# A change to a kernel

A Trainium2 kernel in raw Bass. Each change is traced through the code before it is run; then its result is given, and at the end why.

## The inputs

From the reference program:

~~~python
kernel_name = 'mk_xattn_ffn_d4_seqx_r8_657b22'
~~~

The reference program's inputs, by name, type and shape:

~~~text
x: float32 [4, 512, 128]
ctx_1024: float32 [4, 77, 128]
mask_BxS2_bk0: bool [4, 77]
mask_1x1xSxS2_fk1: float32 [1, 1, 512, 77]
L0_xattn_kv_gate: float32 []
L0_xattn_gamma_media: float32 [128]
L0_xattn_beta_media: float32 [128]
L0_xattn_gamma_lat: float32 [128]
L0_xattn_beta_lat: float32 [128]
L0_xattn_Wq: float32 [128, 512]
L0_xattn_Wk: float32 [128, 512]
L0_xattn_Wv: float32 [128, 512]
L0_xattn_Wout: float32 [512, 128]
L0_ffn_w_gate_w: float32 [128, 8]
L0_ffn_w_gate_b: float32 [8]
L0_ffn_W1: float32 [8, 128, 32]
L0_ffn_b1: float32 [8, 32]
L0_ffn_W2: float32 [8, 32, 128]
L0_ffn_b2: float32 [8, 128]
L1_xattn_Wq: float32 [128, 128]
L1_xattn_bq: float32 [128]
L1_xattn_Wk: float32 [128, 128]
L1_xattn_bk: float32 [128]
L1_xattn_Wv: float32 [128, 128]
L1_xattn_bv: float32 [128]
L1_xattn_Wo: float32 [128, 128]
L1_xattn_bo: float32 [128]
L1_ffn_w12: float32 [8, 256, 128]
L1_ffn_w3: float32 [8, 128, 128]
L1_ffn_shared_w1: float32 [512, 128]
L1_ffn_shared_w2: float32 [512, 128]
L1_ffn_shared_w3: float32 [128, 512]
L1_ffn_router_w: float32 [8, 128]
L1_ffn_expert_bias: float32 [8]
L2_xattn_Wq: float32 [128, 128]
L2_xattn_Wk: float32 [128, 128]
L2_xattn_Wv: float32 [128, 128]
L2_xattn_Wo: float32 [128, 128]
L2_ffn_gate_w: float32 [8, 128]
L2_ffn_gate_b: float32 [8]
L2_ffn_w1: float32 [8, 256, 128]
L2_ffn_b1: float32 [8, 256]
L2_ffn_w3: float32 [8, 256, 128]
L2_ffn_b3: float32 [8, 256]
L2_ffn_w2: float32 [8, 128, 128]
L2_ffn_b2: float32 [8, 128]
L2_ffn_sw1: float32 [256, 128]
L2_ffn_sb1: float32 [256]
L2_ffn_sw3: float32 [256, 128]
L2_ffn_sb3: float32 [256]
L2_ffn_sw2: float32 [128, 128]
L2_ffn_sb2: float32 [128]
L3_xattn_ln_gamma: float32 [128]
L3_xattn_ln_beta: float32 [128]
L3_xattn_w_q: float32 [128, 1024]
L3_xattn_w_kv: float32 [128, 2048]
L3_xattn_w_out: float32 [1024, 128]
L3_xattn_b_out: float32 [128]
L3_xattn_gate: float32 [1]
L3_ffn_router_w: float32 [16, 128]
L3_ffn_router_b: float32 [16]
L3_ffn_expert_w: float32 [16, 128, 128]
~~~

## The kernel

This version passes the check below. Parts that the changes do not touch are left out, as marked.

~~~python
from contextlib import ExitStack
import concourse.bass as bass
from concourse import mybir
ALU = mybir.AluOpType
ACT = mybir.ActivationFunctionType
AX = mybir.AxisListType.X
F32 = mybir.dt.float32
BF16 = mybir.dt.bfloat16
I32 = mybir.dt.int32
B = 4
S = 512
QT = S // 128
D = 128
KC = 77
KA = B * KC
BANK = 512
ROWS = 81
LN_EPS = 1e-5
NEG = -1e9
NEG_INF = -1e30
KEEP = S // 2
BITS = 31
UNROLL = 4
COLS = {}
# ... lines 25 to 29 left out
NCOLS = _at
ROWC = {}
# ... lines 32 to 35 left out
NROWC = _at
FW = {"f0": 8 + 256, "f1": 8 + 1024 + 2048, "f2": 8 + 9 * 512, "f3": 16 + 2048}
FOFF = {"f0": 0, "f1": FW["f0"], "f2": FW["f0"] + FW["f1"], "f3": FW["f0"] + FW["f1"] + FW["f2"]}
NFW = sum(FW.values())
STAGES_PER_BATCH = 3
STAGE = -(-NFW // (B * STAGES_PER_BATCH))
PW = {}
# ... lines 43 to 47 left out
NPW = _at
def build(nc, A, out, STAGES=8):
    with ExitStack() as ctx:
        def sb(name, shape, dt=F32):
            return ctx.enter_context(nc.sbuf_tensor(name, shape, dt))
        def sem(name):
            return ctx.enter_context(nc.semaphore(name))
        def sems(prefix, names):
            return {n: sem(prefix + n) for n in names.split()}
# ... lines 57 to 90 left out
        nm = sb("nm", [128, QT, ROWS + 15], BF16)
        nmT = sb("nmT", [ROWS, S], BF16)
        mx = sb("mx", [128, QT, 16])
        mr1 = sb("mr1", [128, QT, 16])
# ... lines 95 to 100 left out
        ps = ctx.enter_context(nc.psum_tensor("ps", [128, 8 * BANK], F32))
        def bank(i, n=BANK, rows=128, off=0):
            return ps[0:rows, i * BANK + off:i * BANK + off + n]
        def col(name, i=0):
            return cols[:, COLS[name][0] + i:COLS[name][0] + i + 1]
        def rowv(name):
            return rowc[:, ROWC[name][0]:ROWC[name][0] + ROWC[name][1]]
        def pwv(name):
            return pw[:, PW[name][0]:PW[name][0] + PW[name][1]]
# ... lines 110 to 112 left out
        MX = work[:, 2560:3072].bitcast(BF16).rearrange("p (h k) -> p h k", h=2)
# ... lines 114 to 145 left out
        N = sems("n_", "st var ep rstd xn tp xt xh xl st2 var2 ep2 rstd2 xn2")
        R = sems("p_", "gld gp gh gl mp mh ml vp ve vh vc vm")
        ATT = "mxp mx sT ex pl pv rc on"
        Z = sems("z_", "nmc nm nmt nmT atp at op")
        done = sem("done")
        L = [sems(f"a{i}_", ATT + (" res" if i % 2 else "")) for i in range(4)]
# ... lines 152 to 156 left out
        DIM = [64, 8, 8, 64]
        NH = [8, 16, 16, 16]
        WV = [512, 128, 128, 1024]
        GB = [sum(NH[:l]) // 4 for l in range(4)]
        HB = [sum(NH[:l]) for l in range(4)]
        CB = [sum(B * NH[k] * DIM[k] // 128 for k in range(l)) for l in range(4)]
        VB = [sum(B * ((w + 511) // 512) for w in WV[:l]) for l in range(4)]
        SC = [0.125, 8 ** -0.5, 8 ** -0.5, 0.125]
        def norm_of(i, b):
            return {"n": B * i + b, "n2": (B if i == 6 else 0) + b, "b": b, "i": i, "double": i in (0, 6),
                    "gamma": {0: "gamma_lat", 6: "ln_gamma"}.get(i), "beta": {0: "beta_lat", 6: "ln_beta"}.get(i)}
        def batches(eng, i, body):
            with eng.Fori(0, B - 1) as b:
                body(b, norm_of(i, b), norm_of(i, b + 1))
            body(B - 1, norm_of(i, B - 1), None if i in (1, len(order) - 1) else norm_of(i + 1, 0))
# ... lines 172 to 188 left out
        def dve_scale(dve, m, second=False):
            rs, out_, n = (N["rstd2"], N["xn2"], m["n2"]) if second else (N["rstd"], N["xn"], m["n"])
            dve.wait_ge(rs, n + 1)
            if not second and not (isinstance(m["n"], int) and m["n"] == 0):
                dve.wait_ge(N["tp"], m["n"])
            src = xn[:, :, :] if second else x[:, m["b"], :, :]
            for j in range(QT):
                last = nc.vector.tensor_scalar(xn[:, j, :], src[:, j, :], mv[:, j, 0:1], rstd[:, j:j + 1],
                                               ALU.subtract, ALU.mult)
            last.then_inc(out_, 1)
        def dve_norm(dve, m):
            dve_stats(dve, m)
            dve_scale(dve, m)
            if m["double"]:
                dve_stats(dve, m, True)
                dve_scale(dve, m, True)
        def pool_rstd(pool, m, second=False):
            var, ep, rs, n = (N["var2"], N["ep2"], N["rstd2"], m["n2"]) if second else (N["var"], N["ep"], N["rstd"], m["n"])
            pool.wait_ge(var, n + 1)
            nc.gpsimd.tensor_tensor(veps[:], mv[:, :, 1], epst[:], ALU.add).then_inc(ep, 1)
            pool.wait_ge(ep, n + 1)
            nc.gpsimd.tensor_tensor(rstd[:], veps[:], mhalf[:], ALU.pow).then_inc(rs, 1)
        def pool_low(pool, m):
            pool.wait_ge(N["xh"], m["n"] + 1)
            nc.gpsimd.tensor_tensor(xl[:, m["b"], :], xt[:], xh[:, m["b"], :], ALU.subtract).then_inc(N["xl"], 1)
        def pool_norm(pool, m):
            pool_rstd(pool, m)
            if m["double"]:
                pool_rstd(pool, m, True)
            pool_low(pool, m)
        def pe_norm(pe, m):
            pe.wait_ge(N["xn2"] if m["double"] else N["xn"], (m["n2"] if m["double"] else m["n"]) + 1)
            for j in range(QT):
                last = nc.tensor.transpose(bank(7, 128, off=128 * j), xn[:, j, :], identf[:])
            last.then_inc(N["tp"], 1)
        def act_norm(act, m):
            act.wait_ge(N["tp"], m["n"] + 1)
            if not (isinstance(m["n"], int) and m["n"] == 0):
                act.wait_ge(N["xl"], m["n"])
            if m["gamma"]:
                nc.scalar.activation(xt[:], bank(7), ACT.Identity, bias=col(m["beta"]), scale=col(m["gamma"])).then_inc(N["xt"], 1)
            else:
                nc.scalar.activation(xt[:], bank(7), ACT.Copy).then_inc(N["xt"], 1)
            act.wait_ge(N["xt"], m["n"] + 1)
            nc.scalar.activation(xh[:, m["b"], :], xt[:], ACT.Copy).then_inc(N["xh"], 1)
        def keys_parts(l):
            return (ch, cl) if l else (cxh, cxl)
        cxh = sb("cxh", [128, KA], BF16)
        cxl = sb("cxl", [128, KA], BF16)
        def v_steps(l):
            w = NH[l] * DIM[l]
            for b in range(B):
                for c in range(0, w, 512):
                    n = min(512, w - c)
                    hh = n // DIM[l]
                    d1 = DIM[l] + 1
                    o = (b * NH[l] + c // DIM[l]) * d1
                    yield b, c, n, [v[0:KC, o:o + hh * d1].rearrange("p (h d) -> p h d", d=d1)[:, :, 0:DIM[l]] for v in (Vh, Vl)]
        def sp_prep(sp, l):
            if l:
                sp.wait_ge(Z["atp"], CB[l])
            sp.dma_start(gw[0:DIM[l], :, 0:NH[l], :], A[f"g{l}"]).then_inc(R["gld"], 16)
        def pe_prep(pe, l):
            kh, kl = keys_parts(l)
            pe.wait_ge(R["gld"], 16 * (l + 1))
            J = DIM[l]
            if l == 1:
# ... lines 256 to 259 left out
                last.then_inc(m1["up"], 1)
            for g in range(NH[l] // 4):
                if g >= 2:
                    pe.wait_ge(R["gh"], GB[l] + g - 1)
# ... lines 264 to 269 left out
            if l == 0:
                pe.wait_ge(c0["xl"], 1)
            for h in range(NH[l]):
                if h % 4 == 0:
                    pe.wait_ge(R["gh"], GB[l] + h // 4 + 1)
# ... lines 275 to 307 left out
        def act_prep(act, l):
            if l == 1:
                act.wait_ge(m1["up"], 1)
                nc.scalar.activation(uws, bank(7, 32), ACT.Copy, scale=SC[1]).then_inc(m1["us"], 1)
            for g in range(NH[l] // 4):
                act.wait_ge(R["gp"], GB[l] + g + 1)
                o = bank(g % 2)
# ... lines 315 to 320 left out
            if l == 1:
                act.wait_ge(m1["us"], 1)
            for h in range(NH[l]):
                act.wait_ge(R["mp"], HB[l] + h + 1)
                o = bank(2 + h % 2, KA)
# ... lines 326 to 341 left out
            if l != 1:
                act.wait_ge(R["vm"], l + 1)
                for n, (b, c, w, dst) in enumerate(v_steps(l)):
                    act.wait_ge(R["vp"], VB[l] + n + 1)
                    src = bank(5 + n % 2, w, KC).rearrange("p (h d) -> p h d", d=DIM[l])
                    nc.scalar.activation(dst[0], src, ACT.Copy).then_inc(R["vh"], 1)
        def dve_prep(dve, l):
            for g in range(NH[l] // 4):
                dve.wait_ge(R["gh"], GB[l] + g + 1)
                o = Gl[:, 4 * g:4 * g + 4, :].rearrange("p h d -> p (h d)")
                nc.vector.scalar_tensor_tensor(o, bank(g % 2), SC[l], Gh[:, 4 * g:4 * g + 4, :].rearrange("p h d -> p (h d)"),
                                               ALU.mult, ALU.subtract).then_inc(R["gl"], 1)
            for h in range(NH[l]):
                dve.wait_ge(R["mh"], HB[l] + h + 1)
                nc.vector.tensor_tensor(Ml[:, h, :], bank(2 + h % 2, KA), Mh[:, h, :], ALU.subtract).then_inc(R["ml"], 1)
            dve.wait_ge(R["vm"], l + 1)
            for n, (b, c, w, dst) in enumerate(v_steps(l)):
                src = bank(5 + n % 2, w, KC).rearrange("p (h d) -> p h d", d=DIM[l])
                dve.wait_ge(R["vh"], VB[l] - (VB[1 + 1] - VB[1] if l > 1 else 0) + n + 1)
                nc.vector.tensor_tensor(dst[1], src, dst[0], ALU.subtract).then_inc(R["ve"], 1)
        def pool_prep(pool, l):
            if l:
                pool.wait_ge(L[l - 1]["pv"], B * (16 if l > 1 else 8 * 5))
            nc.gpsimd.memset(Vl[:], 0.0)
            nc.gpsimd.memset(Vh[:], 1.0).then_inc(R["vm"], 1)
# ... lines 367 to 383 left out
            vf = full[0][0:KC, :].rearrange("p (h d) -> p h d", d=8)
            vh, vl_ = [v[0:KC, 0:B * 16 * 9].rearrange("p (h d) -> p h d", d=9)[:, :, 0:8] for v in (Vh, Vl)]
            nc.gpsimd.tensor_copy(vh, vf).then_inc(R["vc"], 1)
            pool.wait_ge(R["vc"], 3)
            nc.gpsimd.tensor_tensor(vl_, vf, vh, ALU.subtract).then_inc(R["ve"], B)
            pool.wait_ge(m1["bqf"], 1)
            for b in range(B):
                last = nc.gpsimd.tensor_tensor(bqm[:, b, :, :], bqf[:, b * KC:(b + 1) * KC].unsqueeze(1).to_broadcast([16, 16, KC]),
                                               delta[:, :].unsqueeze(2).to_broadcast([16, 16, KC]), ALU.mult)
            last.then_inc(m1["chain"], 1)
            pool.wait_ge(m1["in_"], 16)
            n = 1
            nc.gpsimd.tensor_scalar(negm, negm, NEG, 1.0, ALU.mult, ALU.mult).then_inc(m1["chain"], 1)
            src = negm
            for i in range(3):
                n += 1
                pool.wait_ge(m1["chain"], n)
                nc.gpsimd.tensor_copy(mpart[i], src).then_inc(m1["chain"], 1)
                if i < 2:
                    n += 1
                    pool.wait_ge(m1["chain"], n)
                    nc.gpsimd.tensor_tensor(mres, src, mpart[i], ALU.subtract).then_inc(m1["chain"], 1)
                    src = mres
        GROUPS = [(0, 6), (6, 6), (12, 4)]
        def vslice(l, b, h):
            d1 = DIM[l] + 1
            return [v[0:KC, bass.ds((b * 16 + h) * d1, d1)] for v in (Vh, Vl)]
        MAX_STEPS = {8: (0, 1), 9: (2, 3), 10: (4, 5), 11: (6, 7), 12: (8,), 13: (9,), 14: (10,), 15: (11,)}
        def pe_max(pe, l, b, j):
            s = L[l]
            q, g = divmod(j, 3)
            h0, n = GROUPS[g]
            if j == 0:
                pe.wait_ge(N["xh"], s["first"] + b + 1)
            if j >= 2:
                pe.wait_ge(s["mx"], b * 12 + j - 1)
            xq = xh[:, b, 128 * q:128 * q + 128]
            o = bank(j % 2, n * KC).rearrange("p (h k) -> p h k", h=n)
            last = nc.tensor.matmul(o, xq, Mh[:, h0:h0 + n, bass.ds(b * KC, KC)], start=True, stop=l != 1)
            if l == 1:
                nc.tensor.matmul(o, ones[0:16, 0:128], bqm[:, b, h0:h0 + n, :], start=False, stop=False)
                for i in range(3):
                    last = nc.tensor.matmul(o, mpart[i][:, 128 * q:128 * q + 128],
                                            identb[0:KC, 0:KC].unsqueeze(1).to_broadcast([KC, n, KC]),
                                            start=False, stop=i == 2)
            last.then_inc(s["mxp"], 1)
        def dve_max(dve, l, b, j):
            s = L[l]
            q, g = divmod(j, 3)
            h0, n = GROUPS[g]
            dve.wait_ge(s["mxp"], b * 12 + j + 1)
            nc.vector.tensor_reduce(mx[:, q, h0:h0 + n], bank(j % 2, n * KC).rearrange("p (h k) -> p h k", h=n),
                                    AX, ALU.max).then_inc(s["mx"], 1)
        def ahead(m, nx):
            return nx is not None and nx["i"] == m["i"]
        def pe_scores(pe, l, b, h):
            s = L[l]
            if h >= 3:
                pe.wait_ge(m1["sm"] if l == 1 else s["ex"], b * 16 + h - 2)
            o = bank(2 + h % 3, S, KC)
            mh, ml = Mh[:, h, bass.ds(b * KC, KC)], Ml[:, h, bass.ds(b * KC, KC)]
            nc.tensor.matmul(o, mh, xh[:, b, :], start=True, stop=False)
            nc.tensor.matmul(o, mh, xl[:, b, :], start=False, stop=False)
            nc.tensor.matmul(o, ml, xh[:, b, :], start=False, stop=False)
            nc.tensor.matmul(o, sel0[:, h:h + 1].to_broadcast([ROWS, KC]), nmT[:], start=False, stop=True).then_inc(s["sT"], 1)
        def pe_begin(pe, l, b):
            pe_shift(pe, L[l], b)
            pe.wait_ge(N["xl"], L[l]["first"] + b + 1)
            for h in range(3):
                pe_scores(pe, l, b, h)
        def pe_attn(pe, l, b, m, nx):
            s = L[l]
            def values(h):
                pe.wait_ge(s["pl"], b * 16 + h + 1)
                d1 = DIM[l] + 1
                vh, vl_ = vslice(l, b, h)
                for q in range(QT):
                    if l == 3:
                        if h >= 2 and q == 0:
                            pe.wait_ge(s["on"], b * 16 + h - 1)
                        o = bank(5 + h % 2, d1, off=q * d1)
                    else:
                        o = bank(5 + q // 2, d1, off=(q % 2) * 16 * d1 + h * d1)
                    ph, pl = Ph[h % 3][0:KC, 128 * q:128 * q + 128], Pl[h % 3][0:KC, 128 * q:128 * q + 128]
                    nc.tensor.matmul(o, ph, vh, start=True, stop=False)
                    nc.tensor.matmul(o, ph, vl_, start=False, stop=False)
                    last = nc.tensor.matmul(o, pl, vh, start=False, stop=True)
                last.then_inc(s["pv"], 1)
            for h in range(16):
                if h < 13:
                    pe_scores(pe, l, b, h + 3)
                if ahead(m, nx):
                    for j in MAX_STEPS.get(h, ()):
                        pe_max(pe, l, nx["b"], j)
                values(h)
                if h == 5 and nx:
                    pe_norm(pe, nx)
            if nx:
                pe.wait_ge(N["xt"], nx["n"] + 1)
            if ahead(m, nx):
                pe.wait_ge(m1["sm"] if l == 1 else s["ex"], b * 16 + 16)
                pe_begin(pe, l, nx["b"])
            pe_out(pe, s, b, NH[l] * DIM[l] // 128, f"wo{l}", 16 if l == 3 else 2)
        def pe_shift(pe, s, b):
            pe.wait_ge(Z["nm"], s["zb"] + b + 1)
            o = bank(0, 256).bitcast(BF16)
            for q in range(QT):
                last = nc.tensor.transpose(o[0:ROWS, 128 * q:128 * q + 128], nm[:, q, 0:ROWS], identb[:])
            last.then_inc(Z["nmt"], 1)
            pe.wait_ge(Z["nmT"], s["zb"] + b + 1)
        def pe_out(pe, s, b, nchunk, wo, n_on):
            pe.wait_ge(s["on"], b * n_on + n_on)
            for c in range(nchunk):
                if c >= 2:
                    pe.wait_ge(Z["at"], s["cb"] + b * nchunk + c - 1)
                for q in range(QT):
                    last = nc.tensor.transpose(bank(c % 2, 128, off=128 * q), attn[:, q, 128 * c:128 * c + 128], identf[:])
                last.then_inc(Z["atp"], 1)
                if c:
                    pe_out_chunk(pe, s, b, c - 1, nchunk, wo)
            pe_out_chunk(pe, s, b, nchunk - 1, nchunk, wo)
        def pe_out_chunk(pe, s, b, c, nchunk, wo):
            pe.wait_ge(Z["at"], s["cb"] + b * nchunk + c + 1)
            for q in range(QT):
                last = nc.tensor.matmul(bank(7, 128, off=128 * q), aT[:, c % 2, 128 * q:128 * q + 128],
                                        pwv(wo)[:, 128 * c:128 * c + 128], start=(c == 0 and q == 0),
                                        stop=(c == nchunk - 1), skip_group_check=True)
            last.then_inc(Z["op"], 1)
        def act_out(act, s, b, nchunk):
            for c in range(nchunk):
                act.wait_ge(Z["atp"], s["cb"] + b * nchunk + c + 1)
                if c >= 2:
                    act.wait_ge(Z["op"], s["cb"] + b * nchunk + c - 1)
                nc.scalar.activation(aT[:, c % 2, :], bank(c % 2), ACT.Copy).then_inc(Z["at"], 1)
        def act_exp(act, s, n0, n, rows, bias=None, src=None):
            src = bank(3 + n % 2, S, rows) if src is None else src
            kw = {} if bias is None else {"bias": bias}
            if n >= 3:
                act.wait_ge(s["pv"], n0 + n - 2)
            nc.scalar.activation(Ph[n % 3][0:rows, :], src, ACT.Exp, **kw)
            if n >= 2:
                act.wait_ge(s["pl"], n0 + n - 1)
            nc.scalar.activation(Pf[n % 2][0:rows, :], src, ACT.Exp, **kw).then_inc(s["ex"], 1)
        def pool_attn(pool, l, b, m, nx):
            for h in range(16):
                pool_parts(pool, L[l], b * 16, h, KC)
                if h == 0 and nx:
                    pool_rstd(pool, nx)
                if h == 2 and nx and nx["double"]:
                    pool_rstd(pool, nx, True)
                if h == 10 and nx:
                    pool_low(pool, nx)
        def pool_parts(pool, s, n0, n, rows):
            pool.wait_ge(s["ex"], n0 + n + 1)
            nc.gpsimd.tensor_tensor(Pl[n % 3][0:rows, :], Pf[n % 2][0:rows, :], Ph[n % 3][0:rows, :],
                                    ALU.subtract).then_inc(s["pl"], 1)
        def act_attn(act, l, b, m, nx):
            s = L[l]
            if l == 1:
                nc.scalar.activation(bqb, bqT[:, b, :], ACT.Copy).then_inc(m1["bqb"], 1)
            if l == 1:
                act.wait_ge(m1["bqb"], b + 1)
            for h in range(16):
                if l == 1:
                    act.wait_ge(m1["sm"], b * 16 + h + 1)
                    act_exp(act, s, b * 16, h, KC, bqb[:, h:h + 1], masked[h % 3])
                else:
                    act.wait_ge(s["sT"], b * 16 + h + 1)
                    act_exp(act, s, b * 16, h, KC, src=bank(2 + h % 3, S, KC))
                if h == 7 and nx:
                    act_norm(act, nx)
            if ahead(m, nx):
                act_shift(act, s, nx["b"])
            act_out(act, s, b, NH[l] * DIM[l] // 128)
        def act_shift(act, s, b):
            act.wait_ge(Z["nmt"], s["zb"] + b + 1)
            nc.scalar.activation(nmT[:], bank(0, 256).bitcast(BF16)[0:ROWS, :], ACT.Copy).then_inc(Z["nmT"], 1)
        def dve_shift(dve, s, b, H, steps):
            dve.wait_ge(s["mx"], b * steps + steps)
            nc.vector.tensor_copy(nm[:, :, 0:H], mx[:, :, 0:H]).then_inc(Z["nmc"], 1)
            dve.wait_ge(Z["nmc"], (s["zb"] + b) * 4 + 1)
            nc.vector.tensor_tensor(mr1[:, :, 0:H], mx[:, :, 0:H], nm[:, :, 0:H], ALU.subtract).then_inc(Z["nmc"], 1)
            dve.wait_ge(Z["nmc"], (s["zb"] + b) * 4 + 2)
            nc.vector.tensor_copy(nm[:, :, 32:32 + H], mr1[:, :, 0:H]).then_inc(Z["nmc"], 1)
            dve.wait_ge(Z["nmc"], (s["zb"] + b) * 4 + 3)
            nc.vector.tensor_tensor(mr2[:, :, 0:H], mr1[:, :, 0:H], nm[:, :, 32:32 + H], ALU.subtract).then_inc(Z["nmc"], 1)
            dve.wait_ge(Z["nmc"], (s["zb"] + b) * 4 + 4)
            nc.vector.tensor_copy(nm[:, :, 64:64 + H], mr2[:, :, 0:H]).then_inc(Z["nm"], 1)
        def dve_attn(dve, l, b, m, nx):
            s = L[l]
            if nx:
                dve_stats(dve, nx)
            if l == 3:
                for h in range(16):
                    if ahead(m, nx):
                        for j in MAX_STEPS.get(h, ()):
                            dve_max(dve, l, nx["b"], j)
                        if h == 15:
                            dve_shift(dve, s, nx["b"], 16, 12)
                    dve_head(dve, s, b, h, 16, 1)
                    if h == 1 and nx:
                        dve_scale(dve, nx)
                        if nx["double"]:
                            dve_stats(dve, nx, True)
                    if h == 3 and nx and nx["double"]:
                        dve_scale(dve, nx, True)
            elif l == 1:
                def add_mask(h):
                    dve.wait_ge(s["sT"], b * 16 + h + 1)
                    if h >= 3:
                        dve.wait_ge(s["ex"], b * 16 + h - 2)
                    nc.vector.tensor_tensor(masked[h % 3], bank(2 + h % 3, S, KC), negm, ALU.add).then_inc(m1["sm"], 1)
                add_mask(0)
                add_mask(1)
                for h in range(16):
                    if h < 14:
                        add_mask(h + 2)
                    if h == 2 and nx:
                        dve_scale(dve, nx)
                    if ahead(m, nx):
                        for j in MAX_STEPS.get(h, ()):
                            dve_max(dve, l, nx["b"], j)
            else:
                if nx:
                    dve_scale(dve, nx)
                    if nx["double"]:
                        dve_stats(dve, nx, True)
                        dve_scale(dve, nx, True)
                if ahead(m, nx):
                    for j in range(3 * QT):
                        dve_max(dve, l, nx["b"], j)
            if l != 3:
                if ahead(m, nx):
                    dve_shift(dve, s, nx["b"], 16, 12)
                dve.wait_ge(s["pv"], b * 16 + 16)
                for i in range(2):
                    o = bank(5 + i, 288).rearrange("p (q h d) -> p q h d", q=2, d=9)
                    nc.vector.reciprocal(rec[:, 2 * i:2 * i + 2, :], o[:, :, :, 8]).then_inc(s["rc"], 1)
                    dve.wait_ge(s["rc"], b * 2 + i + 1)
                    nc.vector.tensor_tensor(attn[:, 2 * i:2 * i + 2, 0:128].rearrange("p q (h d) -> p q h d", d=8),
                                            o[:, :, :, 0:8], rec[:, 2 * i:2 * i + 2, :].unsqueeze(3).to_broadcast([128, 2, 16, 8]),
                                            ALU.mult).then_inc(s["on"], 1)
            n = NH[l] * DIM[l] // 128
            dve.wait_ge(Z["op"], s["cb"] + b * n + n)
            dve_res(dve, l, s, b)
        def dve_head(dve, s, b, h, H, nc_):
            dve.wait_ge(s["pv"], (b * H + h + 1) * nc_)
            o = bank(5 + h % 2, QT * 65).rearrange("p (q d) -> p q d", d=65)
            nc.vector.reciprocal(rec[:, :, h], o[:, :, 64]).then_inc(s["rc"], 1)
            dve.wait_ge(s["rc"], b * H + h + 1)
            nc.vector.tensor_tensor(attn[:, :, 64 * h:64 * h + 64], o[:, :, 0:64],
                                    rec[:, :, h:h + 1].to_broadcast([128, QT, 64]), ALU.mult).then_inc(s["on"], 1)
        def dve_res(dve, l, s, b):
            xb = x[:, b, :, :].rearrange("p q d -> p (q d)")
            if l == 1:
                nc.vector.tensor_tensor(xb, bank(7), xb, ALU.add).then_inc(s["res"], 1)
                dve.wait_ge(s["res"], b + 1)
                nc.vector.tensor_tensor(x[:, b, :, :], x[:, b, :, :], rowv("bo").unsqueeze(1).to_broadcast([128, QT, D]),
                                        ALU.add).then_inc(done, 1)
            elif l == 3:
                nc.vector.scalar_tensor_tensor(xb, bank(7), tg[:, 0:1], xb, ALU.mult, ALU.add).then_inc(s["res"], 1)
# ... lines 645 to 665 left out
        def keys0_at(n):
            return ([0] if n == 11 else []) + [j // 4 + 1 for j in MAX0.get(n, ()) if j % 4 == 1 and j < STEPS0 - 4]
        def pe_keys_max(pe, b, h):
            if h == 0:
                pe.wait_ge(kq["kgh"], b + 1)
            else:
                pe.wait_ge(kmp["xh"], b * 8 + h)
            nc.tensor.matmul(bank(7), Gh[:, h, :], kgh[:, b, :], start=True, stop=True).then_inc(kmp["xp"], 1)
        def act_keys_max(act, b, h):
            act.wait_ge(kmp["xp"], b * 8 + h + 1)
            nc.scalar.activation(MX[:, h % 2, :], bank(7), ACT.Copy).then_inc(kmp["xh"], 1)
        def pe_max0(pe, b, j):
            h, q = divmod(j, 4)
            if q == 0:
                pe.wait_ge(kmp["xh"], b * 8 + h + 1)
            xq = xh[:, b, 128 * q:128 * q + 128]
            nc.tensor.matmul(bank(0), xq, MX[:, h % 2, :], start=True, stop=True)
            o = bank(1, KC)
            nc.tensor.matmul(o, xq, Mh[:, h, bass.ds(b * KC, KC)], start=True, stop=False)
            nc.tensor.matmul(o, ones[0:1, 0:128], negr[:, bass.ds(b * KC, KC)], start=False, stop=True).then_inc(L[0]["mxp"], 1)
        def dve_max0(dve, b, j):
            h, q = divmod(j, 4)
            dve.wait_ge(L[0]["mxp"], b * STEPS0 + j + 1)
            nc.vector.tensor_reduce(mx[:, q, h:h + 1], ps[:, 0:512 + KC], AX, ALU.max).then_inc(L[0]["mx"], 1)
        def pe_first0(pe):
            pe.wait_ge(N["xh"], 1)
            pe_keys_max(pe, 0, 0)
            for j in range(STEPS0):
                if j:
                    pe.wait_ge(L[0]["mx"], j)
                pe_max0(pe, 0, j)
                if j % 4 == 1 and j < STEPS0 - 4:
                    pe_keys_max(pe, 0, j // 4 + 1)
        def pe_attn0(pe, b, m, nx):
            s = L[0]
            def keys(h):
                if h:
                    pe.wait_ge(kmp["ml"], b * 8 + h)
                nc.tensor.matmul(bank(2), Gh[:, h, :], kgh[:, b, :], start=True, stop=False)
                nc.tensor.matmul(bank(2), Gh[:, h, :], kgl[:, b, :], start=False, stop=False)
                nc.tensor.matmul(bank(2), Gl[:, h, :], kgh[:, b, :], start=False, stop=True).then_inc(kmp["mp"], 1)
            def latent_values(c):
                if c >= 2:
                    pe.wait_ge(vl["e"], b * 4 + c - 1)
                nc.tensor.matmul(bank(5 + c % 2), kgf[:, 128 * c:128 * c + 128], pwv("wv0"), start=True, stop=True).then_inc(vl["p"], 1)
            pe.wait_ge(kq["kgl"], b + 1)
            latent_values(0)
            latent_values(1)
            keys(0)
            pe_shift(pe, s, b)
            latent_values(2)
            latent_values(3)
            pe.wait_ge(N["xl"], s["first"] + b + 1)
            def scores(n):
                h, c = divmod(n, 5)
                if n >= 2:
                    pe.wait_ge(s["ex"], b * 40 + n - 1)
                if c == 0:
                    pe.wait_ge(kmp["ml"], b * 8 + h + 1)
                if c < 4:
                    o, w = bank(3 + n % 2), 128
                    mh, ml = MLh[:, h % 2, 128 * c:128 * c + 128], MLl[:, h % 2, 128 * c:128 * c + 128]
                else:
                    o, w = bank(3 + n % 2, S, KC), KC
                    mh, ml = Mh[:, h, bass.ds(b * KC, KC)], Ml[:, h, bass.ds(b * KC, KC)]
                nc.tensor.matmul(o, mh, xh[:, b, :], start=True, stop=False)
                nc.tensor.matmul(o, mh, xl[:, b, :], start=False, stop=False)
                nc.tensor.matmul(o, ml, xh[:, b, :], start=False, stop=False)
                nc.tensor.matmul(o, sel0[:, h:h + 1].to_broadcast([ROWS, w]), nmT[:], start=False, stop=True).then_inc(s["sT"], 1)
            def values(n):
                h, c = divmod(n, 5)
                pe.wait_ge(s["pl"], b * 40 + n + 1)
                if c == 0:
                    if h >= 2:
                        pe.wait_ge(s["on"], b * 8 + h - 1)
                    elif h == 0:
                        pe.wait_ge(vl["e"], b * 4 + 4)
                w = 128 if c < 4 else KC
                for q in range(QT):
                    vh, vlo = ([v[:, c, h, :] for v in (VLh, VLl)] if c < 4 else
                               [v[0:KC, bass.ds((b * 8 + h) * 65, 65)] for v in (Vh, Vl)])
                    o = bank(5 + h % 2, 65, off=65 * q)
                    ph, pl = Ph[n % 3][0:w, 128 * q:128 * q + 128], Pl[n % 3][0:w, 128 * q:128 * q + 128]
                    nc.tensor.matmul(o, ph, vh, start=(c == 0 and q == 0), stop=False, skip_group_check=True)
                    nc.tensor.matmul(o, ph, vlo, start=False, stop=False, skip_group_check=True)
                    last = nc.tensor.matmul(o, pl, vh, start=False, stop=c == 4, skip_group_check=True)
                last.then_inc(s["pv"], 1)
            scores(0)
            scores(1)
            for n in range(UNITS0):
# ... lines 756 to 759 left out
                if n == 7 and nx:
                    pe_norm(pe, nx)
                if ahead(m, nx):
                    if n == 11:
                        pe_keys_max(pe, nx["b"], 0)
# ... lines 765 to 772 left out
            if nx:
                pe.wait_ge(N["xt"], nx["n"] + 1)
            pe_out(pe, s, b, 4, "wo0", 8)
        def act_gate_keys(act, m):
            act.wait_ge(N["xt"], m["n"] + 1)
            nc.scalar.activation(kgf, xt[:], ACT.Copy, scale=col("kv_gate")).then_inc(kq["kg"], 1)
            act.wait_ge(kq["kg"], m["b"] + 1)
            nc.scalar.activation(kgh[:, m["b"], :], kgf, ACT.Copy).then_inc(kq["kgh"], 1)
        def act_first0(act):
            act_gate_keys(act, norm_of(0, 0))
            for h in range(8):
                act_keys_max(act, 0, h)
        def act_attn0(act, b, m, nx):
            s = L[0]
            def keys(h):
                act.wait_ge(kmp["mp"], b * 8 + h + 1)
                nc.scalar.activation(MLh[:, h % 2, :], bank(2), ACT.Copy).then_inc(kmp["mh"], 1)
            def latent_values(c):
                act.wait_ge(vl["p"], b * 4 + c + 1)
                nc.scalar.activation(VLh[:, c, :, 0:64], bank(5 + c % 2).rearrange("p (h d) -> p h d", d=64), ACT.Copy).then_inc(vl["h"], 1)
# ... lines 793 to 800 left out
            for n in range(UNITS0):
# ... lines 802 to 805 left out
                if n == 8 and nx:
                    act_norm(act, nx)
                    if ahead(m, nx):
                        act_gate_keys(act, nx)
                if ahead(m, nx):
                    for h in keys0_at(n - 1):
                        act_keys_max(act, nx["b"], h)
            act_out(act, s, b, 4)
        def dve_attn0(dve, b, m, nx):
            s = L[0]
            def keys(h):
                dve.wait_ge(kmp["mh"], b * 8 + h + 1)
                nc.vector.tensor_tensor(MLl[:, h % 2, :], bank(2), MLh[:, h % 2, :], ALU.subtract).then_inc(kmp["ml"], 1)
            def latent_values(c):
                dve.wait_ge(vl["h"], b * 4 + c + 1)
                nc.vector.tensor_tensor(VLl[:, c, :, 0:64], bank(5 + c % 2).rearrange("p (h d) -> p h d", d=64),
                                        VLh[:, c, :, 0:64], ALU.subtract).then_inc(vl["e"], 1)
# ... lines 823 to 829 left out
            for n in range(UNITS0):
# ... lines 831 to 834 left out
                if n == 4 and nx and nx["double"]:
                    dve_scale(dve, nx, True)
                if ahead(m, nx):
                    for j in MAX0.get(n, ()):
                        dve_max0(dve, nx["b"], j)
# ... lines 840 to 845 left out
            dve_head(dve, s, b, 7, 8, 5)
            if ahead(m, nx):
                dve_shift(dve, s, nx["b"], 8, STEPS0)
            dve.wait_ge(Z["op"], s["cb"] + b * 4 + 4)
            dve_res(dve, 0, s, b)
        def dve_weights(dve, b, k):
            n = b * STAGES_PER_BATCH + k
            dve.wait_ge(fsp["ld"], n * 16 + 16)
            h, l_ = [part[:, bass.ds(n * STAGE, STAGE)] for part in (fh, fl)]
            nc.vector.tensor_copy(h, stage).then_inc(fsp["hi"], 1)
            dve.wait_ge(fsp["hi"], n + 1)
            nc.vector.tensor_tensor(l_, stage, h, ALU.subtract).then_inc(fsp["lo"], 1)
        def pool_attn0(pool, b, m, nx):
            s = L[0]
            for n in range(UNITS0):
                pool_parts(pool, s, b * 40, n, 128 if n % 5 < 4 else KC)
                if n == 0 and nx:
                    pool_rstd(pool, nx)
                if n == 3 and nx and nx["double"]:
                    pool_rstd(pool, nx, True)
                if n == 10 and nx:
                    pool_low(pool, nx)
                    if ahead(m, nx):
                        pool_gate_keys(pool, nx)
        def pool_gate_keys(pool, m):
            pool.wait_ge(kq["kgh"], m["b"] + 1)
            nc.gpsimd.tensor_tensor(kgl[:, m["b"], :], kgf, kgh[:, m["b"], :], ALU.subtract).then_inc(kq["kgl"], 1)
        FN = "c lg sp h "
        F = [sems(f"f{i}_", FN + more) for i, more in enumerate(("lgs g", "yo gt xo aa", "lgs yo gt xo aa t1 t2 bb cc dd ee ff ys m7", "lgs"))]
        for i in range(4):
            L[i].update(first=2 * i * B, first2=B if i == 3 else 0, zb=i * B, cb=CB[i])
            F[i].update(first=(2 * i + 1) * B)
        EN = [8, 8, 8, 16]
        TOP = [2, 2, 2, 6]
# ... lines 880 to 888 left out
        def fw(f, off, n, part=fh):
            return part[:, FOFF[f"f{f}"] + off:FOFF[f"f{f}"] + off + n]
        def pe_router(pe, f, b):
            s = F[f]
            E = EN[f]
            pe.wait_ge(N["xl"], s["first"] + b + 1)
            for q in range(QT):
                o = bank(7, E, off=E * q)
                a, c = xh[:, b, 128 * q:128 * q + 128], xl[:, b, 128 * q:128 * q + 128]
                nc.tensor.matmul(o, a, fw(f, 0, E), start=True, stop=False)
                nc.tensor.matmul(o, a, fw(f, 0, E, fl), start=False, stop=False)
                last = nc.tensor.matmul(o, c, fw(f, 0, E), start=False, stop=True)
            last.then_inc(s["lg"], 1)
        def chainer(eng, sem_, b, per):
            n = [0]
            def link(ins):
                n[0] += 1
                ins.then_inc(sem_, 1)
                eng.wait_ge(sem_, b * per + n[0])
            return link, n
        def dve_rank(dve, link, f, score):
            E = EN[f]
# ... lines 911 to 926 left out
        def dve_logits(dve, link, f, b, bias):
            s = F[f]
            E = EN[f]
            dve.wait_ge(s["lg"], b + 1)
            src = bank(7, QT * E).rearrange("p (q e) -> p q e", e=E)
            if bias:
                link(nc.vector.tensor_tensor(lg[:, :, 0:E], src, rowv(bias).unsqueeze(1).to_broadcast([128, QT, E]), ALU.add))
            else:
                link(nc.vector.tensor_copy(lg[:, :, 0:E], src))
        def dve_softmax(dve, link, f, b):
            s = F[f]
            E = EN[f]
            link(nc.vector.tensor_reduce(rsm[:, :, 0:1], lg[:, :, 0:E], AX, ALU.max))
            link(nc.vector.tensor_tensor(lg[:, :, 0:E], lg[:, :, 0:E], rsm[:, :, 0:1].to_broadcast([128, QT, E]), ALU.subtract))
            nc.vector.memset(rsm[:, :, 3:4], 0.0).then_inc(s["lgs"], 1)
            dve.wait_ge(s["sp"], b + 1)
            link(nc.vector.tensor_reduce(rsm[:, :, 1:2], sc_[:, :, 0:E], AX, ALU.add))
            link(nc.vector.reciprocal(rsm[:, :, 2:3], rsm[:, :, 1:2]))
            link(nc.vector.tensor_tensor(sc_[:, :, 0:E], sc_[:, :, 0:E], rsm[:, :, 2:3].to_broadcast([128, QT, E]), ALU.mult))
        def act_exp_logits(act, f, b):
            s = F[f]
            act.wait_ge(s["lgs"], b + 1)
            nc.scalar.activation(sc_[:, :, 0:EN[f]], lg[:, :, 0:EN[f]], ACT.Exp).then_inc(s["sp"], 1)
# ... lines 950 to 953 left out
        RT = work[0:32, 4096:4608]
# ... lines 955 to 964 left out
            def pe_batch(b, m, nx):
                pe_router(pe, 0, b)
                for g in range(2):
                    o = bank(g)
                    wh, wl = fw(0, 8 + 128 * g, 128), fw(0, 8 + 128 * g, 128, fl)
                    nc.tensor.matmul(o, wh, xh[:, b, :], start=True, stop=False)
                    nc.tensor.matmul(o, wh, xl[:, b, :], start=False, stop=False)
                    nc.tensor.matmul(o, wl, xh[:, b, :], start=False, stop=True).then_inc(s["h"], 1)
                if nx:
                    pe.wait_ge(s["lgs"], b + 1)
                    pe_norm(pe, nx)
# ... lines 976 to 998 left out
        def act_f0(act):
            s = F[0]
            def act_batch(b, m, nx):
                act_exp_logits(act, 0, b)
                for g in range(2):
                    act.wait_ge(s["h"], 2 * b + g + 1)
                    nc.scalar.activation(G0[:, b, g, :], bank(g), ACT.Gelu, bias=col("b1", g)).then_inc(s["g"], 1)
                if nx:
                    act_norm(act, nx)
            batches(act, 1, act_batch)
            if ("a", 1) in order:
                act_prep(act, 1)
        def dve_f0(dve):
            s = F[0]
            def dve_batch(b, m, nx):
                PER = 12
                link, n = chainer(dve, s["c"], b, PER)
                if nx:
                    dve_stats(dve, nx)
                dve_logits(dve, link, 0, b, "w_gate_b")
                dve_softmax(dve, link, 0, b)
                if nx:
                    dve_scale(dve, nx)
                dve_rank(dve, link, 0, sc_[:, :, 0:8])
                link(nc.vector.tensor_tensor(ms[:, b, :, :], sc_[:, :, 0:8], rank[:, :, 0:8], ALU.mult))
                assert n[0] == PER, n[0]
            batches(dve, 1, dve_batch)
            k = [0]
            def lk(ins):
                k[0] += 1
                ins.then_inc(r0["ch"], 1)
                dve.wait_ge(r0["ch"], k[0])
# ... lines 1031 to 1078 left out
        def pe_hidden_free(pe, s, b, U, nprod, k):
            u = (k - 4) // nprod
            if nprod == 2:
                pe.wait_ge(s["aa"], b * U + u + 1)
            elif k % 4 < 2:
                pe.wait_ge(s["gt"], (b * U + u) * 2 + k % 4 + 1)
            else:
                pe.wait_ge(s["t2"], (b * U + u) * 2 + k % 4 - 1)
        def pe_units(pe, f, b, units, nprod, wdown, whid, nx):
            s = F[f]
            U = len(units)
            def hidden(u):
                for i in range(nprod):
                    k = nprod * u + i
                    if k >= 4:
                        pe_hidden_free(pe, s, b, U, nprod, k)
                    wh, wl = whid(u, i, fh), whid(u, i, fl)
                    o = bank(k % 4)
                    nc.tensor.matmul(o, wh, xh[:, b, :], start=True, stop=False)
                    nc.tensor.matmul(o, wh, xl[:, b, :], start=False, stop=False)
                    nc.tensor.matmul(o, wl, xh[:, b, :], start=False, stop=True).then_inc(s["h"], 1)
            def down(u):
                pe.wait_ge(s["aa"], b * U + u + 1)
                if u >= 2:
                    pe.wait_ge(s["ys" if f == 2 else "yo"], b * U + u - 1)
                for q in range(QT):
                    last = nc.tensor.matmul(bank(5 + u % 2, 128, off=128 * q), hb[8 + u % 2][:, 128 * q:128 * q + 128],
                                            wdown(u), start=True, stop=True)
                last.then_inc(s["xo"], 1)
# ... lines 1108 to 1115 left out
        def dve_gated_add(dve, s, b, U, u, g):
            dve.wait_ge(s["xo"], b * U + u + 1)
            if u:
                dve.wait_ge(s["yo"], b * U + u)
            for q in range(QT):
                o = bank(5 + u % 2, 128, off=128 * q)
                xq = x[:, b, q, :]
                if g is None:
                    last = nc.vector.tensor_tensor(xq, o, xq, ALU.add)
                else:
                    last = nc.vector.scalar_tensor_tensor(xq, o, g(q), xq, ALU.mult, ALU.add)
            last.then_inc(s["yo"], 1)
        U1 = [("s", c) for c in range(4)] + [("e", e) for e in range(8)]
        def whid1(u, i, part):
            kind, n = U1[u]
            off = 8 + (512 * i + 128 * n if kind == "s" else 1024 + 256 * n + 128 * i)
            return fw(1, off, 128, part)
        def wdown1(u):
            kind, n = U1[u]
            return pwv("sw3" if kind == "s" else "w3")[:, 128 * n:128 * n + 128]
        def pe_f1(pe):
            def pe_batch(b, m, nx):
                pe_router(pe, 1, b)
                pe_units(pe, 1, b, U1, 2, wdown1, whid1, nx)
            batches(pe, 3, pe_batch)
        def act_f1(act):
            s = F[1]
            U = len(U1)
            def act_batch(b, m, nx):
                act.wait_ge(s["lg"], b + 1)
                nc.scalar.activation(sc_[:, :, 0:8], bank(7, 32).rearrange("p (q e) -> p q e", e=8), ACT.Sigmoid).then_inc(s["sp"], 1)
                for u in range(U):
                    act.wait_ge(s["h"], (b * U + u) * 2 + 1)
                    if u >= 2:
                        act.wait_ge(s["aa"], b * U + u - 1)
                    nc.scalar.activation(hb[u % 2], bank((2 * u) % 4), ACT.Silu).then_inc(s["gt"], 1)
                    if u == 6 and nx:
                        act_norm(act, nx)
            batches(act, 3, act_batch)
        def dve_f1(dve):
            s = F[1]
            U = len(U1)
            def dve_batch(b, m, nx):
                PER = 7
# ... lines 1160 to 1165 left out
                def g_of(u):
                    kind, e = U1[u]
                    return None if kind == "s" else lambda q: gates[:, q, e:e + 1]
# ... lines 1169 to 1188 left out
        both = [hb[7], hb[10]]
        scaled = [P4[:, 2, :], P4[:, 4, :]]
        def whid2(u, i, part):
            return fw(2, 8 + 512 * u + 128 * i, 128, part)
        def wdown2(u):
            return pwv("w2_2")[:, 128 * u:128 * u + 128]
# ... lines 1195 to 1214 left out
                def scale_output(u):
                    act.wait_ge(s["xo"], b * U2 + u + 1)
                    if u >= 2:
                        act.wait_ge(s["yo"], b * U2 + u - 1)
                    for q in range(QT):
                        last = nc.scalar.activation(scaled[u % 2][:, 128 * q:128 * q + 128], bank(5 + u % 2, 128, off=128 * q),
                                                    ACT.Copy, scale=cwx[:, q, u:u + 1])
                    last.then_inc(s["ys"], 1)
# ... lines 1223 to 1242 left out
        def dve_f2(dve):
            s = F[2]
            def dve_batch(b, m, nx):
                PER = 13 + 9
# ... lines 1247 to 1287 left out
            def add_output(u):
                xb = x[:, b, :, :].rearrange("p q d -> p (q d)")
                nc.gpsimd.tensor_tensor(xb, scaled[u % 2], xb, ALU.add).then_inc(s["yo"], 1)
# ... lines 1291 to 1307 left out
        def STEP3(n):
            return 2 * (n // 8) + n % 2, n % 8 // 2
# ... lines 1310 to 1327 left out
        def act_f3(act):
            def act_batch(b, m, nx):
                act_exp_logits(act, 3, b)
                if nx:
                    act_norm(act, nx)
            batches(act, 7, act_batch)
# ... lines 1334 to 1462 left out
        def _(dve):
# ... lines 1464 to 1481 left out
            for k, i in order:
                if k == "a":
# ... lines 1484 to 1487 left out
                    for j in range(12 if i else STEPS0):
                        dve_max(dve, i, 0, j) if i else dve_max0(dve, 0, j)
                    dve_shift(dve, L[i], 0, NH[i], 12 if i else STEPS0)
                    batches(dve, 2 * i, lambda b, m, nx: dve_attn0(dve, b, m, nx) if i == 0 else dve_attn(dve, i, b, m, nx))
                else:
                    (dve_f0, dve_f1, dve_f2, dve_f3)[i](dve)
        @block.tensor
        def _(pe):
            pe.wait_ge(in_w, 16 * 5)
            pe.wait_ge(const, 4)
            pe.wait_ge(c0["xn"], 1)
            for b in range(B):
                last = nc.tensor.transpose(bank(7, KC, off=KC * b), crow[:, b, :], identf[0:KC, 0:KC])
            last.then_inc(c0["tp"], 1)
            pe_prep(pe, 0)
            for k, i in order:
                if k == "a":
                    if i > 1:
                        pe_prep(pe, i)
                    if i == 1:
                        pe.wait_ge(m1["chain"], 7)
                    if i < 2:
                        pe_norm(pe, norm_of(2 * i, 0))
                    pe.wait_ge(R["ml"], HB[i] + NH[i])
                    if i == 0:
                        pe_first0(pe)
                    else:
                        for j in range(12):
                            pe_max(pe, i, 0, j)
                        pe_begin(pe, i, 0)
                    batches(pe, 2 * i, lambda b, m, nx: pe_attn0(pe, b, m, nx) if i == 0 else pe_attn(pe, i, b, m, nx))
                else:
                    pe.wait_ge(done, F[i]["first"])
                    (pe_f0, pe_f1, pe_f2, pe_f3)[i](pe)
def layout(inputs):
    import numpy as np
    bf16 = mybir.dt.np(mybir.dt.bfloat16)
    I = {k: np.asarray(v) for k, v in inputs.items()}
    f = np.float32
    t = {}
    t["x"] = I["x"].reshape(B, QT, 128, D).transpose(2, 0, 1, 3)
    c = I["ctx_1024"]
    t["ctxT"] = c.reshape(KA, D).T
    t["ctxr"] = c.transpose(1, 0, 2)
    mask = I["mask_BxS2_bk0"]
    t["mk8"] = mask.T
    t["mr8"] = mask.reshape(1, KA)
    t["maskT"] = I["mask_1x1xSxS2_fk1"].reshape(S, KC).T
    def whole(v):
        return np.broadcast_to(v.reshape(1, -1), (128, v.size))
    def hidden2(v, sv):
        w = np.concatenate([v, sv[None]], 0)
        return w[:, 0::2].T, w[:, 1::2].T
    b1e, b1o = hidden2(I["L2_ffn_b1"], I["L2_ffn_sb1"])
    b3e, b3o = hidden2(I["L2_ffn_b3"], I["L2_ffn_sb3"])
    hb = np.stack([b1e, b1o, b3e, b3o], 2).reshape(128, 36)
    t["cols"] = np.concatenate([I["L0_xattn_gamma_media"][:, None], I["L0_xattn_beta_media"][:, None],
# ... lines 1545 to 1557 left out
    def heads(wq, wk, n):
        return np.stack([wk.reshape(D, n, -1).transpose(2, 1, 0), wq.reshape(D, n, -1).transpose(2, 1, 0)], 1)
# ... lines 1560 to 1564 left out
    def chunks(w):
        return w.reshape(-1, 128, w.shape[1]).transpose(1, 0, 2).reshape(128, -1)
# ... lines 1567 to 1600 left out
def kernel(**inputs):
# ... lines 1602 to 1607 left out
    for name, a in arrays.items():
        feeds[f"in_{name}"] = a
        aps[name] = nc.dram_tensor(f"in_{name}", a.shape, mybir.dt.from_np(a.dtype), kind="ExternalInput").ap()
    out = nc.dram_tensor("out_x", (128, B, QT, D), F32, kind="ExternalOutput").ap()
# ... lines 1612 to 1615 left out
~~~

## The check

Each version is built for the chip and then run in the instruction-level simulator with its race detector on. The run must end, and the outputs must be finite and agree with the reference within bounds. A version can fail by a data race, a semaphore race, a deadlock, NaN or inf, wrong values, a read of memory that it has not written, or a refusal by the build. The simulator fills memory that was never written with NaN and refuses most reads of bytes that still belong to an earlier tile.

## Change 1, to the kernel above

~~~diff
--- before.py
+++ after.py
@@ -408,7 +408,7 @@
         def vslice(l, b, h):
             d1 = DIM[l] + 1
             return [v[0:KC, bass.ds((b * 16 + h) * d1, d1)] for v in (Vh, Vl)]
-        MAX_STEPS = {8: (0, 1), 9: (2, 3), 10: (4, 5), 11: (6, 7), 12: (8,), 13: (9,), 14: (10,), 15: (11,)}
+        MAX_STEPS = {7: (0, 1), 8: (2, 3), 9: (4, 5), 10: (6, 7), 11: (8, 9), 12: (10,), 13: (11,)}
         def pe_max(pe, l, b, j):
             s = L[l]
             q, g = divmod(j, 3)
@@ -447,7 +447,7 @@
             nc.tensor.matmul(o, ml, xh[:, b, :], start=False, stop=False)
             nc.tensor.matmul(o, sel0[:, h:h + 1].to_broadcast([ROWS, KC]), nmT[:], start=False, stop=True).then_inc(s["sT"], 1)
         def pe_begin(pe, l, b):
-            pe_shift(pe, L[l], b)
+            pe.wait_ge(Z["nmT"], L[l]["zb"] + b + 1)
             pe.wait_ge(N["xl"], L[l]["first"] + b + 1)
             for h in range(3):
                 pe_scores(pe, l, b, h)
@@ -475,22 +475,23 @@
                 if ahead(m, nx):
                     for j in MAX_STEPS.get(h, ()):
                         pe_max(pe, l, nx["b"], j)
+                if h == 15 and ahead(m, nx):
+                    pe_shift(pe, s, nx["b"])
                 values(h)
-                if h == 5 and nx:
+                if h == 4 and nx:
                     pe_norm(pe, nx)
             if nx:
                 pe.wait_ge(N["xt"], nx["n"] + 1)
+            pe_out(pe, s, b, NH[l] * DIM[l] // 128, f"wo{l}", 16 if l == 3 else 2)
             if ahead(m, nx):
                 pe.wait_ge(m1["sm"] if l == 1 else s["ex"], b * 16 + 16)
                 pe_begin(pe, l, nx["b"])
-            pe_out(pe, s, b, NH[l] * DIM[l] // 128, f"wo{l}", 16 if l == 3 else 2)
         def pe_shift(pe, s, b):
             pe.wait_ge(Z["nm"], s["zb"] + b + 1)
             o = bank(0, 256).bitcast(BF16)
             for q in range(QT):
                 last = nc.tensor.transpose(o[0:ROWS, 128 * q:128 * q + 128], nm[:, q, 0:ROWS], identb[:])
             last.then_inc(Z["nmt"], 1)
-            pe.wait_ge(Z["nmT"], s["zb"] + b + 1)
         def pe_out(pe, s, b, nchunk, wo, n_on):
             pe.wait_ge(s["on"], b * n_on + n_on)
             for c in range(nchunk):
@@ -531,7 +532,7 @@
                     pool_rstd(pool, nx)
                 if h == 2 and nx and nx["double"]:
                     pool_rstd(pool, nx, True)
-                if h == 10 and nx:
+                if h == 9 and nx:
                     pool_low(pool, nx)
         def pool_parts(pool, s, n0, n, rows):
             pool.wait_ge(s["ex"], n0 + n + 1)
@@ -550,7 +551,7 @@
                 else:
                     act.wait_ge(s["sT"], b * 16 + h + 1)
                     act_exp(act, s, b * 16, h, KC, src=bank(2 + h % 3, S, KC))
-                if h == 7 and nx:
+                if h == 5 and nx:
                     act_norm(act, nx)
             if ahead(m, nx):
                 act_shift(act, s, nx["b"])
@@ -578,7 +579,7 @@
                     if ahead(m, nx):
                         for j in MAX_STEPS.get(h, ()):
                             dve_max(dve, l, nx["b"], j)
-                        if h == 15:
+                        if h == 14:
                             dve_shift(dve, s, nx["b"], 16, 12)
                     dve_head(dve, s, b, h, 16, 1)
                     if h == 1 and nx:
@@ -603,6 +604,8 @@
                     if ahead(m, nx):
                         for j in MAX_STEPS.get(h, ()):
                             dve_max(dve, l, nx["b"], j)
+                        if h == 13:
+                            dve_shift(dve, s, nx["b"], 16, 12)
             else:
                 if nx:
                     dve_scale(dve, nx)
@@ -612,9 +615,8 @@
                 if ahead(m, nx):
                     for j in range(3 * QT):
                         dve_max(dve, l, nx["b"], j)
+                    dve_shift(dve, s, nx["b"], 16, 12)
             if l != 3:
-                if ahead(m, nx):
-                    dve_shift(dve, s, nx["b"], 16, 12)
                 dve.wait_ge(s["pv"], b * 16 + 16)
                 for i in range(2):
                     o = bank(5 + i, 288).rearrange("p (q h d) -> p q h d", q=2, d=9)
@@ -715,6 +717,7 @@
             pe_shift(pe, s, b)
             latent_values(2)
             latent_values(3)
+            pe.wait_ge(Z["nmT"], s["zb"] + b + 1)
             pe.wait_ge(N["xl"], s["first"] + b + 1)
             def scores(n):
                 h, c = divmod(n, 5)
@@ -1514,6 +1517,7 @@
                     else:
                         for j in range(12):
                             pe_max(pe, i, 0, j)
+                        pe_shift(pe, L[i], 0)
                         pe_begin(pe, i, 0)
                     batches(pe, 2 * i, lambda b, m, nx: pe_attn0(pe, b, m, nx) if i == 0 else pe_attn(pe, i, b, m, nx))
                 else:
~~~

### Trace

1. The hunks in order:
   - `MAX_STEPS` moves the twelve look-ahead max steps from h=8..15 to h=7..13 (banks 0 and 1, `mxp`, `mx`).
   - `pe_begin` no longer calls `pe_shift`; it waits for `Z["nmT"]`.
   - `pe_attn` calls `pe_shift` at h=15 before `values(15)`, moves `pe_norm` to h=4 (bank 7), and runs `pe_out` before `pe_begin`.
   - `pe_shift` loses its closing wait for `nmT` (bank 0).
   - `pool_low` moves from h=10 to 9, and `act_norm` from h=7 to 5.
   - `dve_shift` moves to h=14 (l=3), to h=13 (l=1), and into the else branch (l=2).
   - `pe_attn0` gains the `nmT` wait after `latent_values(3)`.
   - The tensor block calls `pe_shift` before the first `pe_begin`.

2. `MAX_STEPS`. The lists hold 0..11 once each, in order, ending at h=13. PE runs `pe_max` before `values(h)`, with `pe.wait_ge(s["mx"], b * 12 + j - 1)`. With l=3, h=7, b=0 and nx b=1: j=0 needs `xh` and waits for no `mx`; j=1 likewise; j=2 at h=8 waits for mx ≥ 13, which DVE's j=0 reaches at its h=7. DVE does its `dve_max` before `dve_head(h)`, so it does not need `pv` of the same h. For the last, j=11 at h=13 waits for mx ≥ 22, which is step 9. No cycle appears.

3. Is `xh` of the next batch ready by h=7? `act_norm` follows exp 5 on ACT. It waits for `tp`, which `pe_norm` raises after `values(4)`; those need `pl` 5, hence exp 4. Exp 5 needs `pv` ≥ 3 of the batch. PE's `pe_scores(10)` at h=7 waits for `ex` ≥ 8, which ACT reaches after `act_norm`. For l=3 the second scale on DVE follows `dve_head(3)`, which needs `pv` 4, issued before `pe_norm` at h=4. For l=1 `dve_scale` sits at h=2 after `add_mask(4)`, needing sT 5 and ex 2, both earlier. The moved norm is therefore reachable everywhere. `pool_low` at h=9 waits for `xh`, already set by then. The body of `dve_stats` is left out and is not needed for this order.

4. Does the earlier `dve_shift` deadlock? With l=3 at h=14, `dve.wait_ge(s["mx"], b * steps + steps)` is met by DVE's own step 11 at h=13. With l=1 at h=13, step 11 has just been issued; its `mxp` comes from PE at h=13, after `pe_scores(15)` at h=12 and before `values(13)`. `nm` then rises, and PE at h=15 finds it. Writing `nm` needs the previous transposes of `nm` to be done; those lie behind `nmT`, the scores and the max steps of the present batch. The count `(s["zb"] + b) * 4 + 1` is unchanged. This is sound.

5. Bank 0 at h=15, going in. `pe_shift` waits for `Z["nm"]`, which follows mx = 12 of the next batch, so DVE's reads of banks 0 and 1 are complete. The transposes write bank 0 and raise `nmt`. ACT's read comes in `act_shift`, after exp 15: `nc.scalar.activation(nmT[:], bank(0, 256).bitcast(BF16)[0:ROWS, :], ACT.Copy).then_inc(Z["nmT"], 1)`. Overwriting `nmT` there is safe, because exp 15 waited for sT 16 (through `sm` in l=1), so the last score matmul has read the old contents.

6. Bank 0, coming out. The old `pe_shift` ended with `pe.wait_ge(Z["nmT"], ...)`, so PE could not touch bank 0 until ACT had copied it. Now PE goes on with `values(15)` (banks 5 and 6), the wait for `N["xt"]` and `pe_out`. The latter waits only for `s["on"]`, and at c=0 issues `nc.tensor.transpose(bank(c % 2, 128, off=128 * q), attn[...], identf[:])` for q=0..3: bank 0, columns 0..511. `act_shift` reads the first 256 fp32 columns of that bank on partitions 0..80. The new `nmT` wait stands in `pe_begin`, after `pe_out`.

7. Does some other wait order that ACT read before the c=0 transposes? There are three candidates.
   - `N["xt"]` for nx was raised by `act_norm` after exp 5, long before the read.
   - `s["on"]` = b*16+16 (l=3) or b*2+2 (l=1, 2) is raised by DVE after `pv` of head 15. That `pv` follows `pl` 16, hence exp 15, but exp 15 precedes `act_shift` on ACT, so it says nothing about the copy's completion. DVE waits for neither `nmT` nor `at`.
   - `Z["at"]` does lie behind `act_shift` in ACT's queue, yet its wait for c ≥ 2 does not apply at c=0, and the one in `pe_out_chunk` comes after the c=0 transposes.

   With l=1 and l=2 `nchunk` is 1; with l=3 it is 8. The c=0 write is the same in all three. No path from ACT's read to PE's write exists.

8. First trip, l=1, b=0, nx b=1: `pe_shift` raises nmt to zb+2 = 6, with zb=4. ACT may then start its copy. PE waits for `on` ≥ 2, reachable without that copy, and writes bank 0. For b=1 and b=2 it repeats; b=3 has no batch ahead. ACT usually gets there first, since PE still has twelve matmuls and DVE its two divides, but that is timing. The Trainium skill's PSUM page says a TensorE write beside a ScalarE read of the same bank and quadrant must be kept apart with semaphores, even on different columns.

9. Remaining places. In `pe_attn0`, banks 5 and 6 are written by `latent_values` between `pe_shift` and the new `nmT` wait, and the wait precedes `scores`; bank 0 is not written there by a printed line. At a layer's start `pe_begin` follows `pe_shift` immediately and waits for `nmT` before banks 2..4 are used. `pe_begin` after `pe_out` waits for ex = 16 and then `nmT`, both reachable. `act_out` still follows `act_shift` on ACT, which waits only for `nmt`, raised before `pe_out`: no deadlock. Parts of `pe_attn0` and `act_attn0` are left out and decide nothing here.

10. Weighing. Steps 2 to 5 and 9 close. Step 7 stays open on every pass with a batch ahead in layers 1 to 3: ACT's read of bank 0 and PE's c=0 transposes have no semaphore between them. Values would probably still come out right on the simulated timing, and nothing hangs, so the first failure to expect is the race detector's report on PSUM bank 0.

Verdict before the run: it fails with a data race (chance of passing: 5 in 100).

### Result

The version failed with a data race.

~~~text
PsumBankConflict: PSUM bank conflict (core 0): PE WRITE(ps) and the earlier Activation READ(ps) both use PSUM bank 0, partitions 0-31, and nothing orders them: the earlier instruction is Activation instruction #561 and engine PE is only synchronized with Activation instructions through #560.
Prior Instruction I-2153 : ACT Activation wait:S[z_nmt]>=R[Activation_tmp_2150] out=[dt.bfloat16@nmT_set:[[512, 81], [1, 512]]] in=[dt.bfloat16@ps_set:[[8192, 81], [1, 512]], 0, 1, 0] func=ActivationFunctionType.Copy  update:S[z_nmT]++1
Current Instruction I-10781 :  PE Matmult wait:S[a1_on]>=R[PE_tmp_10778] out=[dt.float32@ps_set:[[4096, 128], [1, 128]]] in=[dt.float32@identf_set:[[128, 128], [1, 128]], dt.float32@attn_set:[[4096, 128], [1, 128]]] start_tensor_calc=True stop_tensor_calc=True is_transpose=True tile_size=(128, 128) tile_position=(0, 0) 
~~~

## Trying a fix

Step 7 found it. The message's PE Matmult I-10781, waiting on `a1_on`, is layer 1's c=0 transpose; Activation I-2153 (#561) is the `nmT` copy, while PE is synchronised only through #560. A repair can supply the `Z["nmT"]` wait between `pe_shift` and `pe_out`.

~~~diff
--- before.py
+++ after.py
@@ -483,4 +483,6 @@
             if nx:
                 pe.wait_ge(N["xt"], nx["n"] + 1)
+            if ahead(m, nx):
+                pe.wait_ge(Z["nmT"], s["zb"] + nx["b"] + 1)
             pe_out(pe, s, b, NH[l] * DIM[l] // 128, f"wo{l}", 16 if l == 3 else 2)
             if ahead(m, nx):
~~~

The wait counts ACT's copy for the next batch, so every bank 0 transpose in `pe_out` follows its read. ACT reaches the copy after exp 15 and needs only `nmt`, which PE raised before `values(15)`, so no cycle forms. For layer 1, batch 0 the count is 4 + 1 + 1 = 6, matching `nmt`. The last batch has no shift and skips the wait. A second fault in the moved norm or left-out lines remains possible, but the printed waits cover the moves. Chance of passing: 91 in 100.

The patched version passed the check.

The run confirms that the wait cures the race and that no other fault showed in the simulator; the patched version was not run on a chip. It gives up only the overlap of the `nmT` copy with the first `pe_out` transposes, which shared bank 0, and keeps every move of the change. Inside the loop, the same wait in `pe_begin` is now redundant, but the call at a layer's start still needs it. No run tested each hunk alone.

## Why change 1 failed

The deciding rule is in the Trainium skill's PSUM page: a TensorE write and a ScalarE read of one bank and quadrant need ordering. Before the change, `pe_shift` itself ended on `nmT`, and `pe_begin` ran before `pe_out`. By that page, an overlap on a chip raises `PSUM_COLLISION`, and the reader mostly gets wrong data; this was not run on a chip.

The trace in hindsight. Steps 6 and 7 decided it, by following `on` back to exp 15 and finding that `act_shift` lies behind it.

Two details are false. Step 9 says `pe_begin` after `pe_out` "waits for ex = 16"; in layer 1 the code takes `m1["sm"]`. The step's conclusion stands. Step 3 makes the same slip: it says `pe_scores(10)` waits for `ex` ≥ 8, but in layer 1 it waits for `m1["sm"]`, which at b=0 `add_mask(7)` can raise after only `ex` ≥ 5, before `act_norm`. The `N["xh"]` wait in `pe_max` at j=0 holds PE there until `xh` is ready, and `act_norm` needs nothing from PE after `pe_norm` at h=4, so that step's conclusion stands too.

Step 8's "ACT usually gets there first" is a guess about timing that the result does not measure. Step 9 names left-out parts of `pe_attn0` and `act_attn0` and rests nothing on them. The patched version keeps the other moves unchanged and passes, so the simulator showed no fault in what steps 2 to 5 examined.

To carry over. When a wait is moved out of a helper that hands a PSUM bank to another engine, check that it, or another wait that orders the same read, still stands before the next write to that bank and quadrant. A semaphore raised by an earlier instruction of the reading engine does not cover the later read.
